# Reworked tail of the last batch element: split low-rank update, PSUM bank reuse and two-queue final store

A Trainium2 kernel in raw Bass, reviewed for correctness before it was run.

## The reference

~~~python
import numpy as np
import jax
import jax.numpy as jnp
def _softmax(x, axis=-1):
    return jax.nn.softmax(x, axis=axis)
def _gelu(x):
    return jax.nn.gelu(x, approximate=True)
def _silu(x):
    return jax.nn.silu(x)
def _sigmoid(x):
    return jax.nn.sigmoid(x)
def _layernorm(x, axis=-1, eps=1e-05):
    m = jnp.mean(x, axis=axis, keepdims=True)
    v = jnp.var(x, axis=axis, keepdims=True)
    return (x - m) / jnp.sqrt(v + eps)
def _scatter_add(tgt, idx, src, axis=0):
    return tgt.at[idx].add(src)
def _segment_sum(src, seg, n):
    return jax.ops.segment_sum(src, seg, n)
kernel_name = 'mk_adaln_ffn_d1_seqx_r4_7b7b92'
def setup_inputs(seed: int=0):
    np.random.seed(seed)
    _w = jnp.asarray
    def _rec_inputs():
        import jax
        import jax.numpy as jnp
        _rk = jax.random.key(seed)
        x = -0.000125 + 0.9999 * jax.random.normal(jax.random.fold_in(_rk, 1), (8, 256, 1024), jnp.float32)
        _lenS = 256 - jax.random.randint(jax.random.fold_in(_rk, 7), (8,), 0, max(1, 256 // 4) + 1, jnp.int32)
        _lenS2 = 256 - jax.random.randint(jax.random.fold_in(_rk, 8), (8,), 0, max(1, 256 // 4) + 1, jnp.int32)
        itok_B_3_7 = jax.random.randint(jax.random.fold_in(_rk, 11), (8,), 3, 8, jnp.int32)
        return (x, itok_B_3_7)
    x, itok_B_3_7 = _rec_inputs()
    def _L0_cond_setup():
        import jax, jax.numpy as jnp
        import numpy as np
        MAX_LORAS, OUT, IN = (8, 1024, 1024)
        B, S = (4, 512)
        key = jax.random.key(seed)
        k1, k2, k3 = jax.random.split(key, 3)
        x = jax.random.normal(k1, (B, S, IN), dtype=jnp.float32)
        weight = jax.random.normal(k2, (MAX_LORAS, OUT, IN), dtype=jnp.float32) * 0.02
        adapter_ids = jax.random.randint(k3, (B,), 0, MAX_LORAS, dtype=jnp.int32)
        return {'x': x, 'weight': weight, 'adapter_ids': adapter_ids}
    _L0_cond_all = _L0_cond_setup()
    _L0_cond_in = {k: v for k, v in _L0_cond_all.items() if k in ('weight',)}
    del _L0_cond_all
    def _L0_ffn_setup():
        import jax, jax.numpy as jnp
        import numpy as np
        SCALING = 32.0 / 16.0
        key = jax.random.key(seed)
        ks = jax.random.split(key, 7)
        B, T, D, O, R, E = (4, 512, 1024, 1024, 16, 8)
        x = jax.random.normal(ks[0], (B, T, D), dtype=jnp.float32)
        base_W = jax.random.normal(ks[1], (O, D), dtype=jnp.float32) * D ** (-0.5)
        base_b = jax.random.normal(ks[2], (O,), dtype=jnp.float32) * 0.01
        router_W = jax.random.normal(ks[3], (2 * E - 1, D), dtype=jnp.float32) * D ** (-0.5)
        router_b = jax.random.normal(ks[4], (2 * E - 1,), dtype=jnp.float32) * 0.01
        A = jax.random.normal(ks[5], (E, R, D), dtype=jnp.float32) * D ** (-0.5)
        Bm = jax.random.normal(ks[6], (E, O, R), dtype=jnp.float32) * R ** (-0.5)
        assigned_idx = 0
        others = [i for i in range(E) if i != assigned_idx]
        expert_map = jnp.array([assigned_idx] * E + others, dtype=jnp.int32)
        return {'x': x, 'base_W': base_W, 'base_b': base_b, 'router_W': router_W, 'router_b': router_b, 'A': A, 'B': Bm, 'expert_map': expert_map}
    _L0_ffn_all = _L0_ffn_setup()
    _L0_ffn_in = {k: v for k, v in _L0_ffn_all.items() if k in ('base_W', 'base_b', 'router_W', 'router_b', 'A', 'B', 'expert_map')}
    del _L0_ffn_all
    return {'x': x, 'itok_B_3_7': itok_B_3_7, 'L0_cond_weight': _L0_cond_in['weight'], 'L0_ffn_base_W': _L0_ffn_in['base_W'], 'L0_ffn_base_b': _L0_ffn_in['base_b'], 'L0_ffn_router_W': _L0_ffn_in['router_W'], 'L0_ffn_router_b': _L0_ffn_in['router_b'], 'L0_ffn_A': _L0_ffn_in['A'], 'L0_ffn_B': _L0_ffn_in['B'], 'L0_ffn_expert_map': _L0_ffn_in['expert_map']}
def reference(x, itok_B_3_7, L0_cond_weight, L0_ffn_base_W, L0_ffn_base_b, L0_ffn_router_W, L0_ffn_router_b, L0_ffn_A, L0_ffn_B, L0_ffn_expert_map):
    import jax
    import jax.numpy as jnp
    def _L0_cond_ref(x, weight, adapter_ids):
        import jax, jax.numpy as jnp
        import numpy as np
        MAX_LORAS, OUT, IN = (8, 1024, 1024)
        B, S = (4, 512)
        w = weight[adapter_ids]
        return jnp.einsum('bsi,boi->bso', x, w)
    def _L0_ffn_ref(x, base_W, base_b, router_W, router_b, A, B, expert_map):
        import jax, jax.numpy as jnp
        import numpy as np
        SCALING = 32.0 / 16.0
        E = A.shape[0]
        base_out = jnp.einsum('btd,od->bto', x, base_W) + base_b
        logits = jnp.einsum('btd,nd->btn', x, router_W) + router_b
        probs = jax.nn.softmax(logits, axis=-1)
        topk_p, topk_i = jax.lax.top_k(probs, E)
        mapped = expert_map[topk_i]
        onehot = (mapped[..., None] == jnp.arange(E)).astype(x.dtype)
        w = jnp.einsum('btk,btke->bte', topk_p, onehot)
        h = jnp.einsum('btd,erd->bter', x, A)
        lora = jnp.einsum('bter,eor->bto', h * w[..., None], B) * SCALING
        return base_out + lora
    x = x + _L0_ffn_ref(_L0_cond_ref(x, L0_cond_weight, itok_B_3_7), L0_ffn_base_W, L0_ffn_base_b, L0_ffn_router_W, L0_ffn_router_b, L0_ffn_A, L0_ffn_B, L0_ffn_expert_map)
    return x
_drawn_inputs = setup_inputs
def setup_inputs(seed=0):
    import zlib
    import numpy as np
    out = dict(_drawn_inputs(seed))
    spreads = {}
    factors = {'L0_ffn_base_b': 7.376, 'L0_ffn_router_b': 4.883}
    for name, (base, spread) in spreads.items():
        noise = np.random.default_rng([zlib.crc32(name.encode()), seed]).standard_normal(out[name].shape)
        drawn = base * np.exp(spread * noise) if base else spread * noise
        out[name] = jnp.asarray(drawn.astype(out[name].dtype))
    for name, factor in factors.items():
        out[name] = (out[name] * factor).astype(out[name].dtype)
    return out
~~~

## The kernel before

This version passed the check below.

Parts that the change does not touch are left out, as marked.

~~~python
from contextlib import ExitStack
import concourse.bass as bass
from concourse import mybir
F32 = mybir.dt.float32
F32R = mybir.dt.float32r
I32 = mybir.dt.int32
ALU = mybir.AluOpType
ACT = mybir.ActivationFunctionType
AX = mybir.AxisListType
P = 128
W_SLOTS = 4
F32_CHUNKS = 1
LORA_SCALE = 32.0 / 16.0
WARM_UP = 13
MARK = 3.0e38
SBUF_FROM, SBUF_TO = 16512, 229344
B00, B10, B11, T1, T2, T4, T3 = range(7)
S1, S2, S3 = range(3)
def adaln_ffn_kernel(nc, xT, x, ids, wT, a_t, base_t, b_t, router_t, base_b, router_b, expert_map, out):
    NB, _, KC, T = xT.shape
    OC = wT.shape[1]
    D = KC * P
    NT = T // P
    ER = b_t.shape[0]
    NR = expert_map.shape[0]
    E = (NR + 1) // 2
    R = ER // E
    AR = ER + NR + 1
    KH = KC // 2
    NP = 96
    NH = (D - NP) // 2
    PL = AR + NP
    DH = D // 2
    HALF = NP // 2
    N1, PLAIN, N2 = slice(0, NH), slice(NH, NH + NP), slice(NH + NP, D)
    H1, H2 = slice(0, DH), slice(DH, D)
    AT1, AT2 = slice(0, NH), slice(HALF, DH)
    assert 2 * PL <= 512 and DH <= 512 and OC == 2 * KH and NT == 2 and NB >= 4
    ORDER = [o for j in range(KH) for o in (j, j + KH)]
    PLAIN_ORDER = [*range(KH - 1), *range(KH, KC - 1), KH - 1, KC - 1]
    PIECES = 2
    KP = KC // PIECES
    with ExitStack() as ctx:
        def sem(name):
            return ctx.enter_context(nc.semaphore(name))
        spot = [SBUF_FROM]
        def sb(name, shape, dt=F32, over=None):
            size = 4
            for n in shape[1:]:
                size *= n
            offset = spot[0] if over is None else over
            if over is None:
                spot[0] += (size + 31) // 32 * 32
# ... lines 54 to 115 left out
        def bank(name, shape):
            return ctx.enter_context(nc.psum_tensor(name, shape, F32))
        y_ps = bank("y_ps", [P, 2, 512])
        pl_ps = bank("pl_ps", [P, NT, 512])
        x_ps = bank("x_ps", [P, 512])
        s_ps = bank("s_ps", [P, 3, 512])
        z_ps, w_ps, v_ps = (s_ps[:, i, :] for i in range(3))
        ids_in = sem("ids_in")
        x0_in = sem("x0_in")
        w0_in = sem("w0_in")
        x_in = [sem(f"x_in{h}") for h in range(2)]
        w_in = [sem(f"w_in{s}") for s in range(W_SLOTS)]
        early_in = [sem(f"early_in{i}") for i in range(OC - W_SLOTS)]
        ar_in = sem("ar_in")
        pl_in = [sem(f"pl_in{h}") for h in range(2)]
        r00_in = sem("r00_in")
        r01_in = sem("r01_in")
        r10_in = sem("r10_in")
        r11_in = sem("r11_in")
        b_in = sem("b_in")
        small_in = sem("small_in")
        bias_in = sem("bias_in")
        res_in = [sem(f"res_in{t}") for t in range(NT)]
        stored = [sem(f"stored{t}") for t in range(NT)]
        stored_first = [sem(f"stored_first{t}") for t in range(NT)]
        x0_hi_done = sem("x0_hi_done")
        x0_lo_done = sem("x0_lo_done")
        x_hi_done = sem("x_hi_done")
        x_lo_done = sem("x_lo_done")
        w_hi_done = sem("w_hi_done")
        w_lo_done = sem("w_lo_done")
        ar_hi_done = sem("ar_hi_done")
        ar_lo_done = sem("ar_lo_done")
        pl_hi_done = sem("pl_hi_done")
        pl_lo_done = sem("pl_lo_done")
        blocks_hi_done = sem("blocks_hi_done")
        blocks_lo_done = sem("blocks_lo_done")
        t1_done = sem("t1_done")
        t2_in = sem("t2_in")
        t3_in = sem("t3_in")
# ... lines 156 to 210 left out
        def pair(j):
            return slice(j, j + KH + 1, KH)
        def x_adds(b, i):
            return 4 * b + i - 3
        def z_adds(b, i):
            return 2 * b + i - 1
        @block.sync
        def _(sp):
# ... lines 219 to 221 left out
            def load_w(a, c):
                sp.dma_start(w_raw[:, c % W_SLOTS, :, :],
                             wT[bass.ds(a, 1), ORDER[c]].rearrange("a p k o -> (a p) k o")).then_inc(w_in[c % W_SLOTS], 16)
            def load_x(b, first=False):
                for h in range(2):
                    k = slice(h * KH, (h + 1) * KH)
                    src = xT[b, :, k, :] if first else xT[bass.ds(b, 1), :, k, :].rearrange("b p k t -> (b p) k t")
                    sp.dma_start(x_raw[:, k, 1, :], src).then_inc(x_in[h], 16)
            def load_plain(h):
                k = slice(h * KH, (h + 1) * KH)
                sp.dma_start(pl_raw[:, k, AR:PL], base_t[:, k, PLAIN]).then_inc(pl_in[h], 16)
            def load_block(dst, half, cols, landed):
                sp.dma_start(dst, base_t[:, half * KH:(half + 1) * KH, cols]).then_inc(landed, 16)
            def load_res(b, t, first=False):
                if not first:
                    if isinstance(b, int) and b == 1:
                        sp.wait_ge(stored_first[t], 16)
                    else:
                        sp.wait_ge(stored[t], 16 * (b - 1))
                sp.dma_start(res[:, t, :], x[b, t * P:(t + 1) * P, :] if first else
                             x[bass.ds(b, 1), t * P:(t + 1) * P, :].rearrange("b p d -> (b p) d")).then_inc(res_in[t], 16)
            def store(b, t, cols):
                dst = out[b, t * P:(t + 1) * P, cols] if isinstance(b, int) else \
                    out[bass.ds(b, 1), t * P:(t + 1) * P, cols].rearrange("b p d -> (b p) d")
                sp.dma_start(dst, res[:, t, cols]).then_inc(stored[t], 16)
            def store_element(b, last=False):
                sp.wait_ge(z_added, z_adds(b, 2))
                store(b, 0, slice(0, D))
                if last:
                    sp.wait_ge(v_added, b + 1)
                    store(b, 1, H2)
                sp.wait_ge(x_added, x_adds(b, 4))
                store(b, 1, H1 if last else slice(0, D))
            def stage1_loads(b, this, nxt, last=False):
                for c in range(OC):
                    if c + W_SLOTS < OC or (not last and c < W_SLOTS + 2):
                        sp.wait_ge(y_ps_done, OC * b + c + 1)
                        load_w(this if c + W_SLOTS < OC else nxt, (c + W_SLOTS) % OC)
                    if c in (3, 4):
                        load_res(b, c - 3)
            def stage2_moves(b, nxt):
                sp.wait_ge(y_ps_done, OC * b + OC)
                load_x(b + 1)
                sp.wait_ge(w_ps_done, b + 1)
                for c in (2, 3):
                    load_w(nxt, c)
                store_element(b)
            sp.wait_ge(ids_in, 16)
# ... lines 270 to 277 left out
            for h in range(2):
                load_plain(h)
            load_block(hi_raw[:, :, T4, :], 0, N1, r00_in)
            load_block(hi_raw[:, :, T3, :], 0, N2, r01_in)
            load_block(st_raw[:, :, T4, :], 1, N1, r10_in)
            load_block(st_raw[:, :, T3, :], 1, N2, r11_in)
            for src, dst in ((expert_map, map_i), (router_b, router_bias)):
                sp.dma_start(dst[:, :], src.rearrange("(a n) -> a n", a=1).to_broadcast([P, src.shape[0]])).then_inc(small_in, 16)
            sp.dma_start(b_raw[:, :], b_t).then_inc(b_in, 16)
            sp.dma_start(bias[:, :], base_b.rearrange("(a n) -> a n", a=1).to_broadcast([P, D])).then_inc(bias_in, 16)
            sp.wait_ge(y_ps_done, F32_CHUNKS)
            sp.wait_ge(x0_lo_done, PIECES)
            for t in range(NT):
                load_res(0, t, first=True)
            id1 = adapter(1)
            for c in range(W_SLOTS):
                sp.wait_ge(y_ps_done, W_SLOTS + c + 1)
                load_w(id1, c)
            load_x(1, first=True)
            id2 = adapter(2)
            stage1_loads(1, id1, id2)
            with sp.Fori(1, NB - 2) as b:
                nxt, after = adapter(b + 1), adapter(b + 2)
                stage2_moves(b, nxt)
                stage1_loads(b + 1, nxt, after)
            final = adapter(NB - 1)
            stage2_moves(NB - 2, final)
            stage1_loads(NB - 1, final, None, last=True)
            store_element(NB - 1, last=True)
            sp.wait_ge(stored[0], 16 * (NB - 1))
            sp.wait_ge(stored[1], 16 * NB)
        @block.scalar
        def _(act):
            def evacuate(b, c):
                act.wait_ge(y_ps_done, OC * b + c + 1)
                nc.scalar.copy(y_sum[:, ORDER[c], :], y_ps[:, c % 2, T:2 * T]).then_inc(y_part_done, 1)
            def make_y_hi(b, j):
                act.wait_ge(y_sum_done, OC * b + 2 * j + 2)
                nc.scalar.copy(y_hi[:, pair(j), :], y_sum[:, pair(j), :]).then_inc(y_hi_done, 1)
            def adapter_hi(b, c):
                act.wait_ge(w_in[c % W_SLOTS], 16 * w_uses(b, c))
                nc.scalar.copy(w_hi[:, c % W_SLOTS, :, :], w_raw[:, c % W_SLOTS, :, :]).then_inc(w_hi_done, 1)
            def early_hi(c):
                act.wait_ge(early_in[c - W_SLOTS], 16)
                if c - W_SLOTS >= F32_CHUNKS:
                    act.wait_ge(y_ps_done, c - W_SLOTS + 1)
                nc.scalar.copy(w_hi[:, c % W_SLOTS, :, :], early_raw[c - W_SLOTS][:, :, :]).then_inc(w_hi_done, 1)
            def sums_hi(b):
                act.wait_ge(s_done, KH * b)
                nc.scalar.copy(s_hi[:, :, :, :], s_ps[:, :, :].rearrange("p s (j t) -> p s j t", t=P)).then_inc(s_hi_done, 1)
            def ar_part(b):
                act.wait_ge(ar_done, 2 * b + 2)
                nc.scalar.copy(ar_sum[:, :, :], pl_ps[:, :, PL:PL + AR]).then_inc(ar_part_done, 1)
            def make_x_hi(b):
                for h in range(2):
                    k = slice(h * KH, (h + 1) * KH)
                    act.wait_ge(x_in[h], 16 * b)
                    nc.scalar.copy(x_split[:, k, 0, :], x_raw[:, k, 1, :]).then_inc(x_hi_done, 1)
            def fourth_hi(b):
                act.wait_ge(s4_done, b)
                nc.scalar.copy(y_hi[:, 0:KH, P:T], y_sum[:, 0:KH, P:T]).then_inc(s4_hi_done, 1)
            def exponential(b):
                act.wait_ge(shifted, b + 1)
                nc.scalar.activation(prob[:, :, :], shift[:, :, :], ACT.Exp).then_inc(exp_done, 1)
            def make_hwt_hi(b):
                act.wait_ge(hwt_done, b + 1)
                nc.scalar.copy(hwt_hi[:, :, :], v_ps[:, 0:T].rearrange("p (t n) -> p t n", n=P)).then_inc(hwt_hi_done, 1)
            def ar_hi():
                act.wait_ge(ar_in, 32)
                nc.scalar.copy(pl_hi[:, :, 0:ER], a_raw[:, :, :]).then_inc(ar_hi_done, 1)
                nc.scalar.copy(pl_hi[:, :, ER:ER + NR], router_raw[:, :, :]).then_inc(ar_hi_done, 1)
            def plain_hi(h):
                k = slice(h * KH, (h + 1) * KH)
                act.wait_ge(pl_in[h], 16)
                nc.scalar.copy(pl_hi[:, k, AR:PL], pl_raw[:, k, AR:PL]).then_inc(pl_hi_done, 1)
            def block_hi(block_of, src):
                nc.scalar.copy(st_hi[:, :, block_of, :], src).then_inc(blocks_hi_done, 1)
            def element(b, last=False):
                for c in range(OC):
                    if not last or c + 2 < OC:
# ... lines 358 to 361 left out
                    if isinstance(b, int) and b == 1 and c == 6:
                        act.wait_ge(t4_in, 16)
                        nc.scalar.copy(st_hi[:, :, T4, :], st_raw[:, :, T4, :]).then_inc(t4_hi_done, 1)
                sums_hi(b)
                if isinstance(b, int) and b == 1:
                    act.wait_ge(t3_in, 16)
                    nc.scalar.copy(st_hi[:, :, T3, :], st_raw[:, :, T3, :]).then_inc(t3_hi_done, 1)
                ar_part(b)
# ... lines 370 to 373 left out
                fourth_hi(b)
            act.dma_start(x0_raw[:, :, :], xT[0]).then_inc(x0_in, 16)
            for j in range(PIECES):
                k = slice(j * KP, (j + 1) * KP)
                act.wait_ge(x0_in, 16)
                nc.scalar.copy(x_split[:, k, 0, :], x0_raw[:, k, :]).then_inc(x0_hi_done, 1)
            for c in range(F32_CHUNKS, W_SLOTS):
# ... lines 381 to 383 left out
            for c in range(OC):
# ... lines 385 to 394 left out
                if c == 6:
                    act.wait_ge(r00_in, 16)
                    act.wait_ge(w_lo_done, split(0, OC - 1))
                    block_hi(B00, hi_raw[:, :, T4, :])
            act.wait_ge(r10_in, 16)
            block_hi(B10, st_raw[:, :, T4, :])
            ar_part(0)
            act.wait_ge(t1_done, 1)
            nc.scalar.copy(st_hi[:, :, T1, :], st_raw[:, :, T2, :]).then_inc(t1_hi_done, 1)
            act.wait_ge(r11_in, 16)
            block_hi(B11, st_raw[:, :, T3, :])
            exponential(0)
            act.wait_ge(b_in, 16)
            act.wait_ge(ar_lo_done, 2)
            nc.scalar.copy(b_hi[:, :], b_raw[:, :]).then_inc(b_hi_done, 1)
            make_x_hi(1)
            make_hwt_hi(0)
            for c in (OC, OC + 1):
                adapter_hi(0, c)
            act.wait_ge(t2_in, 16)
            nc.scalar.copy(st_hi[:, :, T2, :], st_raw[:, :, T2, :]).then_inc(t2_hi_done, 1)
            element(1)
            with act.Fori(2, NB - 1) as b:
                element(b)
            element(NB - 1, last=True)
        @block.vector
        def _(dve):
            def adapter_lo(b, c):
                s = c % W_SLOTS
                dve.wait_ge(w_hi_done, split(b, c))
                nc.vector.tensor_tensor(w_lo[:, s, :, :], w_raw[:, s, :, :], w_hi[:, s, :, :], ALU.subtract).then_inc(w_lo_done, 1)
            def early_lo(c):
                dve.wait_ge(w_hi_done, split(0, c))
                dve.wait_ge(y_ps_done, c - W_SLOTS + 1)
                nc.vector.tensor_tensor(w_lo[:, c % W_SLOTS, :, :], early_raw[c - W_SLOTS][:, :, :], w_hi[:, c % W_SLOTS, :, :],
                                        ALU.subtract).then_inc(w_lo_done, 1)
            def make_x_lo(b):
                for h in range(2):
                    k = slice(h * KH, (h + 1) * KH)
                    dve.wait_ge(x_hi_done, 2 * (b - 1) + h + 1)
                    nc.vector.tensor_tensor(x_split[:, k, 1, :], x_raw[:, k, 1, :], x_split[:, k, 0, :],
                                            ALU.subtract).then_inc(x_lo_done, 1)
            def make_y_sum(b, c):
                dve.wait_ge(y_part_done, split(b, c))
                o = ORDER[c]
                nc.vector.tensor_tensor(y_sum[:, o, :], y_ps[:, c % 2, 0:T], y_sum[:, o, :], ALU.add).then_inc(y_sum_done, 1)
            def make_y_lo(b, j):
                dve.wait_ge(y_hi_done, KH * b + j + 1)
# ... lines 443 to 456 left out
            def fourth(b):
                dve.wait_ge(ar_done, 2 * b + 1)
                dve.wait_ge(s_lo_done, b)
                nc.vector.tensor_tensor(y_sum[:, 0:KH, P:T], y_hi[:, KH:KC, 0:P], s_hi[:, S2, :, :], ALU.add).then_inc(s4_part_done, 1)
                nc.vector.tensor_tensor(s4_tmp[:, 0:KH, P:T], y_lo[:, KH:KC, 0:P], s_lo[:, S2, :, :], ALU.add).then_inc(s4_part_done, 1)
                dve.wait_ge(s4_part_done, 2 * b)
                nc.vector.tensor_tensor(y_sum[:, 0:KH, P:T], y_sum[:, 0:KH, P:T], s4_tmp[:, 0:KH, P:T], ALU.add).then_inc(s4_done, 1)
            def fourth_lo(b):
                dve.wait_ge(s4_hi_done, b)
# ... lines 466 to 468 left out
            def routing_logits(b):
# ... lines 470 to 473 left out
                dve.wait_ge(ar_part_done, b + 1)
                nc.vector.tensor_tensor(ar_sum[:, :, :], pl_ps[:, :, 0:AR], ar_sum[:, :, :], ALU.add).then_inc(ar_sum_done, 1)
                dve.wait_ge(ar_sum_done, b + 1)
                nc.vector.tensor_tensor(logits[:, :, :], ar_sum[:, :, ER:ER + NR], per_tile(router_bias[:, :], NR),
                                        ALU.add).then_inc(chain_done, 1)
                dve.wait_ge(chain_done, at + 1)
                nc.vector.tensor_reduce(row_max[:, :], logits[:, :, :], AX.X, ALU.max).then_inc(chain_done, 1)
# ... lines 481 to 488 left out
            def routing_gates(b):
                at = 11 * b
                dve.wait_ge(exp_done, b + 1)
                nc.vector.tensor_reduce(row_sum[:, :], prob[:, :, :], AX.X, ALU.add).then_inc(chain_done, 1)
                dve.wait_ge(chain_done, at + 6)
                for t in range(NT):
# ... lines 495 to 502 left out
                dve.wait_ge(chain_done, at + 10)
                nc.vector.tensor_reduce(gate[:, :, :], by_expert[:, :, :, :], AX.X, ALU.add).then_inc(gate_done, 1)
                dve.wait_ge(gate_done, 2 * b + 1)
                dve.wait_ge(chain_done, at + 11)
# ... lines 507 to 518 left out
            def add_bias(b, t):
                dve.wait_ge(res_in[t], 16 * (b + 1))
                nc.vector.tensor_tensor(res[:, t, :], res[:, t, :], bias[:, :], ALU.add).then_inc(res_biased, 1)
            def add(t, cols, ps):
                return nc.vector.tensor_tensor(res[:, t, cols], ps, res[:, t, cols], ALU.add)
            def take(t, cols, ps):
                return nc.vector.tensor_tensor(res[:, t, cols], res[:, t, cols], ps, ALU.subtract)
            def add_plain(b):
                dve.wait_ge(ar_done, 2 * b + 2)
                nc.vector.tensor_tensor(res[:, :, PLAIN], pl_ps[:, :, AR:PL], res[:, :, PLAIN], ALU.add).then_inc(pl_part_added, 1)
                dve.wait_ge(pl_part_added, b + 1)
                nc.vector.tensor_tensor(res[:, :, PLAIN], pl_ps[:, :, PL + AR:2 * PL], res[:, :, PLAIN], ALU.add).then_inc(pl_added, 1)
            def stage2(b, last):
                second = isinstance(b, int) and b == 1
                dve.wait_ge(res_biased, 2 * b + 2)
                dve.wait_ge(x_ps_done, x_adds(b, 1))
                add(0, N1, x_ps[:, AT1]).then_inc(x_added, 1)
                routing_gates(b)
                dve.wait_ge(z_ps_done, z_adds(b, 1))
                add(1, N2, z_ps[:, AT2]).then_inc(z_added, 1)
                if second:
                    t3_lo()
                else:
                    fourth(b)
                dve.wait_ge(x_ps_done, x_adds(b, 2))
                take(0, N2, x_ps[:, AT1]).then_inc(x_added, 1)
                make_hwt_lo(b)
                if second:
                    fourth(b)
                fourth_lo(b)
                if not last and not second:
                    make_x_lo(b + 1)
                dve.wait_ge(x_ps_done, x_adds(b, 3))
                dve.wait_ge(z_added, z_adds(b, 1))
                take(1, N2, x_ps[:, AT1]).then_inc(x_added, 1)
                if second:
                    t4_lo()
                    make_x_lo(b + 1)
                add_plain(b)
                dve.wait_ge(pl_added, b + 1)
                dve.wait_ge(w_ps_done, b + 1)
                dve.wait_ge(x_added, x_adds(b, 1))
                add(0, H1, w_ps[:, 0:DH]).then_inc(w_added, 1)
                dve.wait_ge(z_ps_done, z_adds(b, 2))
                dve.wait_ge(x_added, x_adds(b, 2))
                add(0, H2, z_ps[:, 0:DH]).then_inc(z_added, 1)
                dve.wait_ge(v_ps_done, b + 1)
                dve.wait_ge(x_added, x_adds(b, 3))
                add(1, H2, v_ps[:, 0:DH]).then_inc(v_added, 1)
                dve.wait_ge(x_ps_done, x_adds(b, 4))
                add(1, H1, x_ps[:, 0:DH]).then_inc(x_added, 1)
            def ar_lo():
                dve.wait_ge(ar_hi_done, 2)
                nc.vector.tensor_tensor(pl_lo[:, :, 0:ER], a_raw[:, :, :], pl_hi[:, :, 0:ER], ALU.subtract).then_inc(ar_lo_done, 1)
                nc.vector.tensor_tensor(pl_lo[:, :, ER:ER + NR], router_raw[:, :, :], pl_hi[:, :, ER:ER + NR],
                                        ALU.subtract).then_inc(ar_lo_done, 1)
            def plain_lo(h):
                k = slice(h * KH, (h + 1) * KH)
                dve.wait_ge(pl_hi_done, h + 1)
                nc.vector.tensor_tensor(pl_lo[:, k, AR:PL], pl_raw[:, k, AR:PL], pl_hi[:, k, AR:PL], ALU.subtract).then_inc(pl_lo_done, 1)
            def block_lo(n, block_of, src):
                dve.wait_ge(blocks_hi_done, n)
                nc.vector.tensor_tensor(st_lo[:, :, block_of, :], src, st_hi[:, :, block_of, :], ALU.subtract).then_inc(blocks_lo_done, 1)
            r00, r01 = hi_raw[:, :, T4, :], hi_raw[:, :, T3, :]
            r10, r11 = st_raw[:, :, T4, :], st_raw[:, :, T3, :]
            r_t1 = st_raw[:, :, T2, :]
            def block_sum_1():
                dve.wait_ge(r00_in, 16)
                dve.wait_ge(r01_in, 16)
                nc.vector.tensor_tensor(r_t1, r01, r00, ALU.add).then_inc(t1_done, 1)
            def t1_lo():
                dve.wait_ge(t1_hi_done, 1)
# ... lines 591 to 598 left out
            def t4_lo():
                dve.wait_ge(t4_hi_done, 1)
                nc.vector.tensor_tensor(st_lo[:, :, T4, :], st_raw[:, :, T4, :], st_hi[:, :, T4, :], ALU.subtract).then_inc(t_lo_done, 1)
            def element(b, last=False):
                second = isinstance(b, int) and b == 1
                dve.wait_ge(z_added, z_adds(b, 0))
                dve.wait_ge(w_added, b)
                dve.wait_ge(v_added, b)
                for c in range(OC):
                    if not last or c + 2 < OC:
                        adapter_lo(b, c + 2)
                    make_y_sum(b, c)
# ... lines 611 to 646 left out
            dve.wait_ge(p1_done, 1)
            take(0, N2, w_ps[:, AT1]).then_inc(p1_added, 1)
            routing_logits(0)
            dve.wait_ge(res_in[1], 16)
            dve.wait_ge(p1_done, 2)
            take(1, N2, x_ps[:, AT1]).then_inc(p1_added, 1)
            t1_lo()
            routing_gates(0)
# ... lines 655 to 667 left out
            dve.wait_ge(pl_added, 1)
            dve.wait_ge(w_ps_done, 1)
            add(0, H1, w_ps[:, 0:DH]).then_inc(w_added, 1)
            dve.wait_ge(z_ps_done, 1)
            add(0, H2, z_ps[:, 0:DH]).then_inc(z_added, 1)
            dve.wait_ge(x_ps_done, 1)
            add(1, H1, x_ps[:, 0:DH]).then_inc(x_added, 1)
            dve.wait_ge(v_ps_done, 1)
            add(1, H2, v_ps[:, 0:DH]).then_inc(v_added, 1)
            element(1)
            with dve.Fori(2, NB - 1) as b:
# ... lines 679 to 681 left out
        def _(pe):
            def stage1_chunk(b, c):
# ... lines 684 to 686 left out
                for k in range(KC):
                    nc.tensor.matmul(y_ps[:, c % 2, :], w_hi[:, s, k, :], x_split[:, k, :, :].rearrange("p s t -> p (s t)"),
                                     start=(k == 0), stop=False)
                    mm = nc.tensor.matmul(y_ps[:, c % 2, 0:T], w_lo[:, s, k, :], x_split[:, k, 0, :], start=False, stop=(k == KC - 1))
                mm.then_inc(y_ps_done, 1)
            def stage1_float32(c):
                if c > 0:
                    pe.wait_ge(w_in[c], 16)
                for k in range(KC):
                    if c == 0 and k == 0:
                        pe.wait_ge(w0_in, 16)
                    if c == 0 and k == 0:
                        pe.wait_ge(x0_in, 16)
                    mm = nc.tensor.matmul(y_ps[:, c, 0:T], w_raw[:, c, k, :], x0_raw[:, k, :], start=(k == 0), stop=(k == KC - 1))
                mm.then_inc(y_ps_done, 1)
            def plain(b, first=False):
                for t, part in ((1, 0), (0, 0), (1, 1), (0, 1)):
                    for k in PLAIN_ORDER[:KC - 2] if part == 0 else PLAIN_ORDER[KC - 2:]:
                        if first and t == 1 and k in (0, KH):
                            pe.wait_ge(pl_lo_done, k // KH + 1)
                        if t == 1 and k < KH:
                            pe.wait_ge(y_lo_done, KH * b + k + 1)
                        hi, lo = (y[:, k, t * P:(t + 1) * P] for y in (y_hi, y_lo))
                        nc.tensor.matmul(pl_ps[:, t, 0:2 * PL], hi, pl_split[:, k, :, :].rearrange("p s n -> p (s n)"), start=(k == 0), stop=False)
                        mm = nc.tensor.matmul(pl_ps[:, t, 0:PL], lo, pl_split[:, k, 0, :], start=False, stop=(k == KC - 1))
                    if part:
                        mm.then_inc(ar_done, 1)
            def product(ps, y_block, block_of, begins=True, at=AT1):
                dst = ps[:, at]
                hi, lo = y_block
                for j in range(KH):
                    nc.tensor.matmul(dst, hi(j), st_hi[:, j, block_of, :], start=begins and j == 0, stop=False, skip_group_check=not begins)
                    nc.tensor.matmul(dst, hi(j), st_lo[:, j, block_of, :], start=False, stop=False, skip_group_check=not begins)
                    mm = nc.tensor.matmul(dst, lo(j), st_hi[:, j, block_of, :], start=False, stop=(j == KH - 1),
                                          skip_group_check=not begins)
                return mm
            def y_block(half, t):
                return [(lambda j, y=y: y[:, half * KH + j, t * P:(t + 1) * P]) for y in (y_hi, y_lo)]
            def s_block(i):
                return [(lambda j, s=s: s[:, i, j, :]) for s in (s_hi, s_lo)]
            def lora_b(t, ps, cols, begins=False):
                dst = ps[:, 0:DH]
                skip = not begins
                nc.tensor.matmul(dst, hwt_hi[:, t, :], b_hi[:, cols], start=begins, stop=False, skip_group_check=skip)
                nc.tensor.matmul(dst, hwt_hi[:, t, :], b_lo[:, cols], start=False, stop=False, skip_group_check=skip)
                return nc.tensor.matmul(dst, hwt_lo[:, t, :], b_hi[:, cols], start=False, stop=True, skip_group_check=skip)
            def transposes():
                for t in range(NT):
                    mm = nc.tensor.matmul(v_ps[:, t * P:(t + 1) * P], hw[:, t, :], ident[:, :], is_transpose=True,
                                          start=(t == 0), stop=True, skip_group_check=True)
                mm.then_inc(hwt_done, 1)
            def first_stage2():
                pe.wait_ge(pad_done, 2)
                pe.wait_ge(ar_lo_done, 2)
                plain(0, first=True)
                pe.wait_ge(blocks_lo_done, 1)
                product(w_ps, y_block(0, 0), B00).then_inc(p1_done, 1)
                product(x_ps, y_block(0, 1), B00).then_inc(p1_done, 1)
                pe.wait_ge(blocks_lo_done, 2)
                pe.wait_ge(p1_added, 1)
                product(w_ps, y_block(1, 0), B10, begins=False)
                pe.wait_ge(p1_added, 2)
                product(x_ps, y_block(1, 1), B10, begins=False)
                pe.wait_ge(t_lo_done, 1)
                product(z_ps, y_block(0, 0), T1, at=AT2)
                pe.wait_ge(hw_done, 1)
                transposes()
                pe.wait_ge(blocks_lo_done, 3)
                product(z_ps, y_block(1, 0), B11, begins=False, at=AT2)
                pe.wait_ge(b_lo_done, 1)
                pe.wait_ge(hwt_lo_done, 1)
                lora_b(0, w_ps, H1).then_inc(w_ps_done, 1)
                lora_b(0, z_ps, H2).then_inc(z_ps_done, 1)
                lora_b(1, x_ps, H1).then_inc(x_ps_done, 1)
                product(v_ps, y_block(0, 1), T1, at=AT2)
                product(v_ps, y_block(1, 1), B11, begins=False, at=AT2)
                lora_b(1, v_ps, H2).then_inc(v_ps_done, 1)
            def stage2(b):
                pe.wait_ge(pl_added, b)
                plain(b)
                pe.wait_ge(x_added, x_adds(b, 0))
                product(x_ps, y_block(0, 0), B00).then_inc(x_ps_done, 1)
                pe.wait_ge(s_lo_done, b)
                pe.wait_ge(z_added, z_adds(b, 0))
                product(z_ps, s_block(S1), T1, at=AT2).then_inc(z_ps_done, 1)
                pe.wait_ge(t_lo_done, 2)
                pe.wait_ge(x_added, x_adds(b, 1))
                product(x_ps, s_block(S2), T2, begins=False).then_inc(x_ps_done, 1)
                pe.wait_ge(hw_done, b + 1)
                pe.wait_ge(v_added, b)
                transposes()
                pe.wait_ge(w_added, b)
                product(w_ps, y_block(1, 0), B10)
                pe.wait_ge(t_lo_done, 3)
                pe.wait_ge(x_added, x_adds(b, 2))
                product(x_ps, s_block(S3), T3, begins=False).then_inc(x_ps_done, 1)
                pe.wait_ge(z_added, z_adds(b, 1))
                pe.wait_ge(s4_lo_done, b)
                product(z_ps, y_block(0, 1), B11, begins=False, at=AT2)
                pe.wait_ge(hwt_lo_done, b + 1)
                lora_b(0, w_ps, H1).then_inc(w_ps_done, 1)
                lora_b(0, z_ps, H2).then_inc(z_ps_done, 1)
                lora_b(1, v_ps, H2, begins=True).then_inc(v_ps_done, 1)
                pe.wait_ge(t_lo_done, 4)
                pe.wait_ge(x_added, x_adds(b, 3))
                product(x_ps, y_block(1, 1), T4, begins=False)
                lora_b(1, x_ps, H1).then_inc(x_ps_done, 1)
            def element(b):
                pe.wait_ge(x_lo_done, 2 * b)
                for c in range(OC):
                    stage1_chunk(b, c)
                stage2(b)
            pe.wait_ge(ident_done, 2)
            for i in range(WARM_UP):
                nc.tensor.matmul(v_ps[:, 0:P], ident[:, :], ident[:, :], start=True, stop=True)
            for c in range(F32_CHUNKS):
                stage1_float32(c)
            pe.wait_ge(x0_lo_done, PIECES)
            for c in range(F32_CHUNKS, OC):
                stage1_chunk(0, c)
            first_stage2()
            with pe.Fori(1, NB - 1) as b:
                element(b)
            element(NB - 1)
        @block.gpsimd
        def _(pool):
            nc.gpsimd.memset(ident[:, :], 0.0).then_inc(ident_done, 1)
            pool.wait_ge(ident_done, 1)
            nc.gpsimd.affine_select(out=ident[:, :], in_=ident[:, :], compare_op=ALU.not_equal, fill=1.0, base=0,
                                    pattern=[[-1, P]], channel_multiplier=1).then_inc(ident_done, 1)
            nc.gpsimd.memset(pl_hi[:, :, AR - 1:AR].bitcast(F32), 0.0).then_inc(pad_done, 1)
            nc.gpsimd.memset(pl_lo[:, :, AR - 1:AR].bitcast(F32), 0.0).then_inc(pad_done, 1)
            def add_block(dst, src, landed):
                pool.dma_start(dst, src, accum_op=ALU.add).then_inc(landed, 16)
            pool.wait_ge(small_in, 32)
            nc.gpsimd.tensor_copy(map_f[:, :], map_i[:, :]).then_inc(mask_done, 1)
            pool.wait_ge(mask_done, 1)
            for e in range(E):
                nc.gpsimd.tensor_scalar(expert_mask[:, e, :], map_f[:, :], float(e), None, ALU.is_equal).then_inc(mask_done, 1)
# ... lines 826 to 829 left out
            pool.wait_ge(t2_in, 16)
            add_block(st_raw[:, :, T4, :], st_raw[:, :, T2, :], t4_in)
            pool.wait_ge(z_added, 1)
            pool.dma_start(out[0, 0:P, :], res[:, 0, :]).then_inc(stored_first[0], 16)
            pool.wait_ge(v_added, 1)
            pool.dma_start(out[0, P:T, :], res[:, 1, :]).then_inc(stored_first[1], 16)
def kernel(x, itok_B_3_7, L0_cond_weight, L0_ffn_base_W, L0_ffn_base_b, L0_ffn_router_W, L0_ffn_router_b,
           L0_ffn_A, L0_ffn_B, L0_ffn_expert_map):
    import numpy as np
    import concourse.bacc as bacc
    from concourse.bass_utils import run_bass_kernel_spmd
    nc = bacc.Bacc("TRN2", target_bir_lowering=False, num_devices=1)
    NB, T, D = x.shape
    NA = L0_cond_weight.shape[0]
    E, R, _ = L0_ffn_A.shape
    NR = L0_ffn_router_W.shape[0]
    KC = D // P
# ... lines 847 to 861 left out
    args = [nc.dram_tensor(f"in_{name}", v.shape, mybir.dt.from_np(v.dtype), kind="ExternalInput").ap() for name, v in arrays.items()]
    args.append(nc.dram_tensor("out", (NB, T, D), F32, kind="ExternalOutput").ap())
# ... lines 864 to 867 left out
~~~

## The change

The change shortens the tail of the last batch element. The low-rank update for columns 128 to 511 of the second token tile goes into `x_ps` before the last block product, so those columns can be added and stored as soon as that product ends. The remaining 128 columns get their update in the freed `w_ps` bank, and the Vector engine adds it with a short extra instruction. The store of the larger piece goes out on the Activation queue while the Sync queue stores the small one.

~~~diff
--- before.py
+++ after.py
@@ -33,8 +33,9 @@
     DH = D // 2
     HALF = NP // 2
     N1, PLAIN, N2 = slice(0, NH), slice(NH, NH + NP), slice(NH + NP, D)
     H1, H2 = slice(0, DH), slice(DH, D)
+    CUT1, CUT2 = slice(0, P), slice(P, DH)
     AT1, AT2 = slice(0, NH), slice(HALF, DH)
     assert 2 * PL <= 512 and DH <= 512 and OC == 2 * KH and NT == 2 and NB >= 4
     ORDER = [o for j in range(KH) for o in (j, j + KH)]
     PLAIN_ORDER = [*range(KH - 1), *range(KH, KC - 1), KH - 1, KC - 1]
@@ -136,8 +137,9 @@
         small_in = sem("small_in")
         bias_in = sem("bias_in")
         res_in = [sem(f"res_in{t}") for t in range(NT)]
         stored = [sem(f"stored{t}") for t in range(NT)]
+        stored_last = sem("stored_last")
         stored_first = [sem(f"stored_first{t}") for t in range(NT)]
         x0_hi_done = sem("x0_hi_done")
         x0_lo_done = sem("x0_lo_done")
         x_hi_done = sem("x_hi_done")
@@ -249,10 +251,13 @@
                 store(b, 0, slice(0, D))
                 if last:
                     sp.wait_ge(v_added, b + 1)
                     store(b, 1, H2)
-                sp.wait_ge(x_added, x_adds(b, 4))
-                store(b, 1, H1 if last else slice(0, D))
+                    sp.wait_ge(x_added, x_adds(b, 5))
+                    store(b, 1, CUT1)
+                else:
+                    sp.wait_ge(x_added, x_adds(b, 4))
+                    store(b, 1, slice(0, D))
             def stage1_loads(b, this, nxt, last=False):
                 for c in range(OC):
                     if c + W_SLOTS < OC or (not last and c < W_SLOTS + 2):
                         sp.wait_ge(y_ps_done, OC * b + c + 1)
@@ -304,8 +309,9 @@
             stage2_moves(NB - 2, final)
             stage1_loads(NB - 1, final, None, last=True)
             store_element(NB - 1, last=True)
             sp.wait_ge(stored[0], 16 * (NB - 1))
+            sp.wait_ge(stored_last, 16)
             sp.wait_ge(stored[1], 16 * NB)
         @block.scalar
         def _(act):
             def evacuate(b, c):
@@ -416,8 +422,10 @@
             element(1)
             with act.Fori(2, NB - 1) as b:
                 element(b)
             element(NB - 1, last=True)
+            act.wait_ge(x_added, x_adds(NB - 1, 4))
+            act.dma_start(out[NB - 1, P:T, CUT2], res[:, 1, CUT2]).then_inc(stored_last, 16)
         @block.vector
         def _(dve):
             def adapter_lo(b, c):
                 s = c % W_SLOTS
@@ -566,8 +574,12 @@
                 dve.wait_ge(x_added, x_adds(b, 3))
                 add(1, H2, v_ps[:, 0:DH]).then_inc(v_added, 1)
                 dve.wait_ge(x_ps_done, x_adds(b, 4))
                 add(1, H1, x_ps[:, 0:DH]).then_inc(x_added, 1)
+                if last:
+                    dve.wait_ge(w_ps_done, b + 2)
+                    dve.wait_ge(x_added, x_adds(b, 4))
+                    add(1, CUT1, w_ps[:, CUT1]).then_inc(x_added, 1)
             def ar_lo():
                 dve.wait_ge(ar_hi_done, 2)
                 nc.vector.tensor_tensor(pl_lo[:, :, 0:ER], a_raw[:, :, :], pl_hi[:, :, 0:ER], ALU.subtract).then_inc(ar_lo_done, 1)
                 nc.vector.tensor_tensor(pl_lo[:, :, ER:ER + NR], router_raw[:, :, :], pl_hi[:, :, ER:ER + NR],
@@ -724,9 +736,9 @@
                 return [(lambda j, y=y: y[:, half * KH + j, t * P:(t + 1) * P]) for y in (y_hi, y_lo)]
             def s_block(i):
                 return [(lambda j, s=s: s[:, i, j, :]) for s in (s_hi, s_lo)]
             def lora_b(t, ps, cols, begins=False):
-                dst = ps[:, 0:DH]
+                dst = ps[:, cols if cols in (CUT1, CUT2) else H1]
                 skip = not begins
                 nc.tensor.matmul(dst, hwt_hi[:, t, :], b_hi[:, cols], start=begins, stop=False, skip_group_check=skip)
                 nc.tensor.matmul(dst, hwt_hi[:, t, :], b_lo[:, cols], start=False, stop=False, skip_group_check=skip)
                 return nc.tensor.matmul(dst, hwt_lo[:, t, :], b_hi[:, cols], start=False, stop=True, skip_group_check=skip)
@@ -760,9 +772,9 @@
                 lora_b(1, x_ps, H1).then_inc(x_ps_done, 1)
                 product(v_ps, y_block(0, 1), T1, at=AT2)
                 product(v_ps, y_block(1, 1), B11, begins=False, at=AT2)
                 lora_b(1, v_ps, H2).then_inc(v_ps_done, 1)
-            def stage2(b):
+            def stage2(b, last=False):
                 pe.wait_ge(pl_added, b)
                 plain(b)
                 pe.wait_ge(x_added, x_adds(b, 0))
                 product(x_ps, y_block(0, 0), B00).then_inc(x_ps_done, 1)
@@ -788,15 +800,22 @@
                 lora_b(0, z_ps, H2).then_inc(z_ps_done, 1)
                 lora_b(1, v_ps, H2, begins=True).then_inc(v_ps_done, 1)
                 pe.wait_ge(t_lo_done, 4)
                 pe.wait_ge(x_added, x_adds(b, 3))
-                product(x_ps, y_block(1, 1), T4, begins=False)
-                lora_b(1, x_ps, H1).then_inc(x_ps_done, 1)
-            def element(b):
+                if last:
+                    lora_b(1, x_ps, CUT2)
+                mm = product(x_ps, y_block(1, 1), T4, begins=False)
+                if last:
+                    mm.then_inc(x_ps_done, 1)
+                    pe.wait_ge(w_added, b + 1)
+                    lora_b(1, w_ps, CUT1, begins=True).then_inc(w_ps_done, 1)
+                else:
+                    lora_b(1, x_ps, H1).then_inc(x_ps_done, 1)
+            def element(b, last=False):
                 pe.wait_ge(x_lo_done, 2 * b)
                 for c in range(OC):
                     stage1_chunk(b, c)
-                stage2(b)
+                stage2(b, last)
             pe.wait_ge(ident_done, 2)
             for i in range(WARM_UP):
                 nc.tensor.matmul(v_ps[:, 0:P], ident[:, :], ident[:, :], start=True, stop=True)
             for c in range(F32_CHUNKS):
@@ -806,9 +825,9 @@
                 stage1_chunk(0, c)
             first_stage2()
             with pe.Fori(1, NB - 1) as b:
                 element(b)
-            element(NB - 1)
+            element(NB - 1, last=True)
         @block.gpsimd
         def _(pool):
             nc.gpsimd.memset(ident[:, :], 0.0).then_inc(ident_done, 1)
             pool.wait_ge(ident_done, 1)
~~~

## The check

The check is the build for the chip, then a run in the instruction-level simulator with its race detector on. The run must end, and the outputs must be finite and agree with the reference within bounds. The ways it can end:

A. it passes
B. a data race: two accesses to the same memory (SBUF, PSUM or DRAM) that nothing orders, a PSUM bank conflict among them
C. a semaphore race: a wait that different increments can meet, or an increment or clear that is not ordered with a wait and can change what the wait sees
D. deadlock or hang: instructions wait on each other for ever, whether the build finds the cycle, the simulator stops, or the run times out
E. NaN or inf turns up in an output or on the way
F. wrong values: finite, but they differ from the reference by more than the check allows
G. a read of memory that was never written or still holds another tile's data, or an access out of bounds
H. the build refuses the kernel: no space, an operand or instruction that the hardware rules do not allow, or a check of the builder such as low-precision accumulation
I. the chip stops the program with an error

## The review, before the run

The sizes are D=1024, T=256, NB=8 and DH=512. The last element is b=7. `AT1` is 0:464, `CUT1` is 0:128 and `CUT2` is 128:512.

**Reuse of `w_ps` (most risk).** The new `lora_b(1, w_ps, CUT1, begins=True)` clears and overwrites a bank that `add(0, H1, w_ps[:, 0:DH])` still needs.
- PE waits `pe.wait_ge(w_added, b + 1)`, which is 8. `w_added` rises once per element, so 8 means element 7's read is done.
- After that, DVE reads only `z_ps`, `v_ps` and `x_ps`, each in its own bank. No PE write shares a bank with a concurrent read.
- The earlier groups in `w_ps` ended with `stop=True`, so a new `start=True` is legal. The next element's `product(w_ps, ..., B10)` already opens the bank that way.
- DVE reads back only columns 0:128, which this group wrote in full.

**Accumulation in `x_ps`.** Moving the `CUT2` update ahead of the T4 product changes the order of writes.
- Both come after `pe.wait_ge(x_added, x_adds(b, 3))`, so DVE's third read is finished.
- The element's first product sets `start` over 0:464 and clears the bits of the whole bank. Columns 464:512 therefore still have clear bits.
- The first of the three low-rank matmuls overwrites 464:512 and accumulates on 128:464. The next two accumulate. The product then accumulates on 0:464. The Trainium skill's PSUM page gives this rule of adding where the bit is set and overwriting where it is clear.
- The old code relied on the same mixed state with its 0:512 update.
- Columns 0:128 lack the update in `x_ps` and receive it once, from `w_ps`. No column is counted twice or left out.

**Operands.** `hwt_lo_done` and `b_lo` were awaited earlier in PE order, and `lora_b` for H2 already used both.
- `cols in (CUT1, CUT2)` compares slices by value. H1 and H2 match neither and keep destination 0:512.
- The 384-column and 128-column matmuls fit one bank.

**Counts.**
- `x_added`: one from element 0 and four from each of seven elements gives 29 = `x_adds(7, 4)`. The extra add makes 30 = `x_adds(7, 5)`.
- `x_ps_done` still rises four times per element. Its last increment moves to the product's last matmul, and PE order covers the earlier update.
- `w_ps_done`: 8 after the tile 0 update, then 9, matching DVE's `b + 2`. The Sync waits are lower values met earlier by the same engine.
- `stored[1]`: six whole stores for elements 1 to 6, plus H2 and CUT1, is 8 × 16 = `16 * NB`. Element 0 uses `stored_first`.
- `stored[0]`: seven stores, unchanged. `stored_last`: one DMA, 16.

**Deadlock.** PE waits for `w_added` 8. DVE reaches that add after `add_plain`, needing `pl_added` 8, `w_ps_done` 8 and `x_adds(b, 1)`, all earlier in PE or DVE order. DVE's last wait needs PE's final update, which needs only that add. The Activation and Sync waits come at the ends of their streams, and neither PE nor DVE waits on them in return.

**Stores from `res`.** The Activation DMA reads columns 128:512 after `x_added` 29, which follows every write to them: the `load_res` DMA, bias, plain columns and the final H1 add.
- The concurrent `add(1, CUT1, ...)` touches 0:128 only.
- It waits for the H1 add through `dve.wait_ge(x_added, x_adds(b, 4))`.
- Sync stores CUT1 only after 30.
- The three DRAM column ranges, 0:128, 128:512 and 512:1024, are disjoint and cover the row. Sync waits for all of them before ending.

**Which trips.** PE, DVE and Activation take the `last` path only for the unrolled element 7. The DVE call for that element is in omitted lines, but `stage2(b, last)` already depended on the flag.

**Numerics.** The same three hi/lo products are summed in a different order, a rounding-level change.

The place that deserves the least trust is the `w_ps` reuse. The `w_added` and `w_ps_done` pair closes it in both directions.

Chances: A 94%, B 2%, C 1%, D 1%, E 0.3%, F 0.7%, G 0.3%, H 0.6%, I 0.1%.

Forecast: A.

## The result

The version passed the check. It also gave the right result on a Trainium2 chip.

## An earlier try

An earlier version of this change failed with a semaphore race:

~~~text
SemaphoreRace: SP (I-2364) waits for semaphore $126 stored1 >= 128, which can be met by SP (I-458) (incremented it to 112), Activation (I-746) (incremented it to 128) and also by Activation (I-746) (incremented it to 128), SP (I-460) (incremented it to 144): on hardware the wait may pass after either.
~~~

From that version to this one:

~~~diff
--- before.py
+++ after.py
@@ -132,18 +132,19 @@
         r00_in = sem("r00_in")
         r01_in = sem("r01_in")
         r10_in = sem("r10_in")
         r11_in = sem("r11_in")
         b_in = sem("b_in")
         small_in = sem("small_in")
         bias_in = sem("bias_in")
         res_in = [sem(f"res_in{t}") for t in range(NT)]
         stored = [sem(f"stored{t}") for t in range(NT)]
+        stored_last = sem("stored_last")
         stored_first = [sem(f"stored_first{t}") for t in range(NT)]
         x0_hi_done = sem("x0_hi_done")
         x0_lo_done = sem("x0_lo_done")
         x_hi_done = sem("x_hi_done")
         x_lo_done = sem("x_lo_done")
         w_hi_done = sem("w_hi_done")
         w_lo_done = sem("w_lo_done")
         ar_hi_done = sem("ar_hi_done")
         ar_lo_done = sem("ar_lo_done")
@@ -303,18 +304,19 @@
             with sp.Fori(1, NB - 2) as b:
                 nxt, after = adapter(b + 1), adapter(b + 2)
                 stage2_moves(b, nxt)
                 stage1_loads(b + 1, nxt, after)
             final = adapter(NB - 1)
             stage2_moves(NB - 2, final)
             stage1_loads(NB - 1, final, None, last=True)
             store_element(NB - 1, last=True)
             sp.wait_ge(stored[0], 16 * (NB - 1))
+            sp.wait_ge(stored_last, 16)
             sp.wait_ge(stored[1], 16 * NB)
         @block.scalar
         def _(act):
             def evacuate(b, c):
                 act.wait_ge(y_ps_done, OC * b + c + 1)
                 nc.scalar.copy(y_sum[:, ORDER[c], :], y_ps[:, c % 2, T:2 * T]).then_inc(y_part_done, 1)
             def make_y_hi(b, j):
                 act.wait_ge(y_sum_done, OC * b + 2 * j + 2)
                 nc.scalar.copy(y_hi[:, pair(j), :], y_sum[:, pair(j), :]).then_inc(y_hi_done, 1)
@@ -416,19 +418,19 @@
             for c in (OC, OC + 1):
                 adapter_hi(0, c)
             act.wait_ge(t2_in, 16)
             nc.scalar.copy(st_hi[:, :, T2, :], st_raw[:, :, T2, :]).then_inc(t2_hi_done, 1)
             element(1)
             with act.Fori(2, NB - 1) as b:
                 element(b)
             element(NB - 1, last=True)
             act.wait_ge(x_added, x_adds(NB - 1, 4))
-            act.dma_start(out[NB - 1, P:T, CUT2], res[:, 1, CUT2]).then_inc(stored[1], 16)
+            act.dma_start(out[NB - 1, P:T, CUT2], res[:, 1, CUT2]).then_inc(stored_last, 16)
         @block.vector
         def _(dve):
             def adapter_lo(b, c):
                 s = c % W_SLOTS
                 dve.wait_ge(w_hi_done, split(b, c))
                 nc.vector.tensor_tensor(w_lo[:, s, :, :], w_raw[:, s, :, :], w_hi[:, s, :, :], ALU.subtract).then_inc(w_lo_done, 1)
             def early_lo(c):
                 dve.wait_ge(w_hi_done, split(0, c))
                 dve.wait_ge(y_ps_done, c - W_SLOTS + 1)
~~~

## Which parts matter

Each of these was run through the same check:

- the change without its part at lines 308 to 420 (from `sp.wait_ge(stored[1], 16 * NB)`) of the kernel before: produced NaN or inf ("output 0 (8, 256, 1024): relative error nan (under 2e-2 is asked for); farthest at (7, 128, 128): nan for 1.4861023426055908; 49152 of 2097152 elements are not finite")

## Why

**The split store.** The last tile-1 row of `out` is written by three DMAs: Sync stores `H2` (512:1024) and `CUT1` (0:128), and Activation stores `CUT2` (128:512). The run without the part around the Activation DMA settles that this store is needed. The element it reports as farthest is (7, 128, 128), the first row and column of that piece, and 49152 elements are not finite, which is 128 rows × 384 columns, the size of the `CUT2` piece.

**Completion of the stores.** The earlier try let the Activation DMA increment `stored[1]`. Elements 1 to 6 bring that semaphore to 96, and the three pieces of the last tile bring it to 144 in any order. The final wait stayed at `16 * NB` = 128, so it could pass with one of the three still outstanding. The detector reported that 128 "can be met by" two different pairs of increments.

In this version the Activation store has `stored_last` and its own wait at 16. `stored[1]` then receives only Sync increments, 96 + 16 + 16 = 128, which is its full total. The Trainium skill's DMA page says that partial increments of DMAs in flight on one semaphore can fill a count early. Raising the old wait to 144 and keeping one semaphore was not run.

**`w_ps` used a second time.** In PE order the tile-0 update ends with `w_ps_done` at 8. DVE reads it in `add(0, H1, w_ps[:, 0:DH])` and raises `w_added` to 8. PE then passes `pe.wait_ge(w_added, b + 1)` and opens a new group with `begins=True`. DVE's second read waits for `w_ps_done` 9. A wait of `b` on PE would let the matmul overwrite the bank before or during DVE's read, and a wait of `b + 1` on DVE would let it read before the new group was complete. Neither slip was run.

**Accumulation in `x_ps`.** The element's first product starts over 0:464, and its start clears the write bits of the whole bank. The `CUT2` update comes with `begins=False`, so its first matmul adds on 128:464 and overwrites on 464:512. The T4 product then adds on 0:464. This is the add-or-overwrite rule of the Trainium skill's PSUM page. Starting that update with `begins=True` would have cleared the bank's bits: the update itself would have overwritten the sums on 128:464, and T4 those on 0:128 (not run). The value check agrees with the rule as used here.

**`res` columns.** `add(1, H1, x_ps[:, 0:DH])` raises `x_added` to 29, and Activation stores 128:512 after that. The later add touches 0:128 only. It waits for 29 because it reads what the H1 add wrote, and it raises the count to 30, for which Sync waits before storing `CUT1`.

**Not settled.** No run removes the `w_added`, `w_ps_done` or `x_added` waits one by one. Nothing printed shows whether the change made the kernel faster.

## On a chip

The version also gave the right result on a Trainium2 chip, so the reuse of the bank and the reordered accumulation held there on that run. One right result does not show that every completion order of the final stores is safe. For that the argument rests on the code: each final wait asks for the full total of its semaphore.

## The review in hindsight

The forecast of A was right. Two steps decided it. The `w_ps` step matched `w_added` 8 and `w_ps_done` 9 in both directions. The store count found `stored[1]` at exactly `16 * NB` and "`stored_last`: one DMA, 16", with the three column ranges covering the row. The NaN run bears out the coverage claim.

One point concerns the ranking, which no run tested. The place named as deserving the least trust was the `w_ps` reuse, while the earlier try failed in the completion count of the stores. The review counted that correctly but did not say why the Activation store has a semaphore of its own. With a shared one the total would be 144 against a wait for 128, which could be worked out from the code without the earlier try. It also passed over `load_res`, whose wait on `stored[1]` for 96 comes before any of the split stores and is safe.

## What to carry to other kernels

When one store is split into several, recount every increment on its completion semaphore and compare the total with the final wait. A wait below the total can pass with a store outstanding, as the earlier try's race report showed. When a second engine issues one of the pieces, a semaphore of its own with its own final wait is a form that passed here. Check also that the pieces cover the whole output: in the simulator the missing piece here showed up as NaN, in as many elements as the piece holds.
